# A change to a kernel

A Trainium2 kernel in Tile. Each change is traced through the code before it is run; then its result is given, and at the end why.

## The inputs

From the reference program:

~~~python
kernel_name = 'mk_xattn_ffn_d2_seqx_r4_06b957'
~~~

The reference program's inputs, by name, type and shape:

~~~text
x: float32 [4, 512, 512]
fside_BxS2xS2_0: float32 [4, 512, 512]
ctx_1024: float32 [4, 512, 256]
L0_ffn_lut: float32 [16]
L0_ffn_gate_idx: int32 [1376, 512]
L0_ffn_up_idx: int32 [1376, 512]
L0_ffn_down_idx: int32 [512, 1376]
L1_xattn_in_proj_w: float32 [512, 256]
L1_xattn_conv_w: float32 [512, 1, 4]
L1_xattn_conv_b: float32 [512]
L1_xattn_x_proj_w: float32 [48, 512]
L1_xattn_dt_proj_w: float32 [512, 16]
L1_xattn_dt_proj_b: float32 [512]
L1_xattn_A_log: float32 [512, 16]
L1_xattn_D: float32 [512]
L1_ffn_gate_w: float32 [512, 32]
L1_ffn_w_gate: float32 [32, 512, 192]
L1_ffn_w_up: float32 [32, 512, 192]
L1_ffn_w_down: float32 [32, 192, 512]
~~~

## The kernel

This version passes the check below. Parts that the changes do not touch are left out, as marked.

~~~python
# ... lines 1 to 5 stand in the diff
from concourse._compat import with_exitstack
from concourse.masks import make_identity, make_upper_triangular
F32 = mybir.dt.float32
BF16 = mybir.dt.bfloat16
F16 = mybir.dt.float16
I32 = mybir.dt.int32
U32 = mybir.dt.uint32
AF = mybir.ActivationFunctionType
ALU = mybir.AluOpType
AX = mybir.AxisListType
PSUM = bass.MemoryType.PSUM
DRAM = bass.MemoryType.DRAM
P = 128
NB = 4
S = 512
HID = 512
NT = NB * S // P
TPB = S // P
KH = HID // P
DC = 256
INTER = 1376
NLUT = 16
NIC = -(-INTER // P)
NST = 16
RANK = 16
NE = 32
# ... lines 32 to 40 stand in the diff
MAGIC = 12582912.0
class Kernel:
    def __init__(self, tc, t):
        self.tc, self.nc, self.t = tc, tc.nc, t
    def constants(self, ctx):
        nc, tc = self.nc, self.tc
        self.const = ctx.enter_context(tc.tile_pool(name="const", bufs=1))
        self.small = ctx.enter_context(tc.tile_pool(name="small", bufs=2))
        self.dram = ctx.enter_context(tc.tile_pool(name="dram", bufs=1, space=DRAM))
        c = self.const
        self.ident = c.tile([P, P], F32, name="ident")
        make_identity(nc, self.ident)
        self.identb = c.tile([P, P], BF16, name="identb")
        nc.vector.tensor_copy(self.identb, self.ident)
        self.magic = c.tile([P, 1], F32, name="magic")
        nc.vector.memset(self.magic, MAGIC)
        self.half = c.tile([P, 4], F32, name="half")
        nc.vector.memset(self.half, 0.5)
        self.mhalf = c.tile([P, 4], F32, name="mhalf")
        nc.vector.memset(self.mhalf, -0.5)
        self.x = c.tile([P, NT, HID], F32, name="x")
    def banks(self, ctx, **bufs):
        self.bufs = bufs
        self.ps = ctx.enter_context(self.tc.tile_pool(name="ps", bufs=2, space=PSUM))
    def bank(self, tag, name, dtype=F32):
        return self.ps.tile([P, 512], dtype, tag=tag, name=name, bufs=self.bufs[tag])
    def layernorm(self, dst, src, n):
# ... lines 68 to 74 left out
        nc.vector.tensor_scalar(rs, mv[:, :, 1], LN_EPS, None, ALU.add)
        nc.gpsimd.tensor_tensor(rs, rs, self.mhalf[:, :n], ALU.pow)
        for i in range(n):
            nc.vector.tensor_scalar(
                dst[:, i, :], src[:, i, :], mv[:, i, 0:1], rs[:, i : i + 1], ALU.subtract, ALU.mult
            )
    def column_absmax(self, rows, n, width, name):
        nc = self.nc
        am = self.small.tile([P, KH], F32, tag=f"am_{name}", name=f"am_{name}")
        for k in range(width // P):
            pt = self.bank("t", "pt_am")
            for i in range(n):
                nc.tensor.transpose(pt[:, i * P : (i + 1) * P], rows[:, i, k * P : (k + 1) * P], self.ident)
            nc.vector.tensor_reduce(am[:, k : k + 1], pt[:, : n * P], AX.X, ALU.max, apply_absolute_value=True)
        return am
    def smoothing(self, am_x, am_w, nk):
# ... lines 91 to 95 left out
        nc.vector.scalar_tensor_tensor(s[:, :nk], am_x[:, :nk], Q_EPS, inv[:, :nk], ALU.max, ALU.mult)
# ... lines 97 to 100 left out
    def along_free(self, col, nk, name):
        pt = self.bank("t", f"pt_{name}")
        for k in range(nk):
            self.nc.tensor.matmul(
                pt[:, k * P : (k + 1) * P],
                lhsT=col[:, k : k + 1].to_broadcast([P, P]),
                rhs=self.ident,
# ... lines 108 to 110 left out
        return pt
    def quantize(self, pool, rows, n, width, col, name):
        nc = self.nc
        nk = width // P
        bc = self.along_free(col, nk, f"col_{name}")
        nc.vector.tensor_tensor(
            rows, rows, bc[:, :width].unsqueeze(1).to_broadcast([P, n, width]), ALU.mult
# ... lines 118 to 120 left out
        nc.vector.tensor_reduce(sc, rows, AX.X, ALU.max, apply_absolute_value=True)
        nc.vector.tensor_scalar(sc, sc, Q_EPS, 1.0 / QMAX, ALU.max, ALU.mult)
        nc.vector.reciprocal(iv, sc)
        for i in range(n):
            nc.scalar.activation(
                rows[:, i, :], rows[:, i, :], AF.Identity, bias=self.magic, scale=iv[:, i : i + 1]
            )
        q = pool.tile([P, n, width], BF16, tag="q", name=f"q_{name}")
        nc.vector.tensor_scalar(q, rows, MAGIC, None, ALU.subtract)
        qT = pool.tile([P, nk, n * P], BF16, tag=f"qT_{name}", name=f"qT_{name}", bufs=1)
        for k in range(nk):
            pt = self.bank("t", "pt_q", BF16)
            for i in range(n):
                nc.tensor.transpose(pt[:, i * P : (i + 1) * P], q[:, i, k * P : (k + 1) * P], self.identb)
            nc.scalar.copy(qT[:, k, :], pt[:, : n * P])
        return qT, sc
    def scales_row(self, pool, sc, name):
        row = pool.tile([P, TPB * P], F32, tag="sc_row", name=f"row_{name}", bufs=1)
        self.nc.scalar.copy(row, self.along_free(sc, TPB, name))
        return row
    def smooth_quant(self, ap, b):
# ... lines 142 to 144 left out
        w = ap.tile([P, TPB, HID], F32, tag="w", name="w", bufs=1)
        nc.sync.dma_start(out=w, in_=t["fside"][b].rearrange("(i p) d -> p i d", p=P))
        dw = ap.tile([P, TPB, DC], F32, tag="dw", name="dw")
        nc.sync.dma_start(out=dw, in_=t["ctx"][b].rearrange("(i p) d -> p i d", p=P))
        yield
        xn = ap.tile([P, TPB, HID], F32, tag="xn", name="xn", bufs=1)
        self.layernorm(xn, xb, TPB)
        am_x = self.column_absmax(xn, TPB, HID, "x")
        yield
        am_w = self.column_absmax(w, TPB, HID, "w")
        am_d = self.column_absmax(dw, TPB, DC, "d")
        yield
        s, inv = self.smoothing(am_x, am_w, KH)
        xT, x_sc = self.quantize(ap, xn, TPB, HID, inv, "x")
        yield
        wT, w_sc = self.quantize(ap, w, TPB, HID, s, "w")
        yield
        w_row = self.scales_row(ap, w_sc, "w")
        a = ap.tile([P, TPB, DC], F32, tag="a", name="a", bufs=1)
        for i in range(TPB):
            ph = self.bank("m", "ph")
            for k in range(KH):
                nc.tensor.matmul(
                    ph, lhsT=xT[:, k, i * P : (i + 1) * P], rhs=wT[:, k, :], start=k == 0, stop=k == KH - 1
                )
            h = ap.tile([P, HID], F32, tag="h", name="h")
            nc.vector.scalar_tensor_tensor(h, ph, x_sc[:, i : i + 1], w_row, ALU.mult, ALU.mult)
            nc.scalar.activation(a[:, i, :], h[:, :DC], AF.Silu)
            nc.vector.tensor_tensor(a[:, i, :], a[:, i, :], h[:, DC:], ALU.mult)
            yield
# ... lines 175 to 177 left out
        yield
        dT, d_sc = self.quantize(ap, dw, TPB, DC, s, "d")
        yield
        d_row = self.scales_row(ap, d_sc, "d")
        for i in range(TPB):
            po = self.bank("m", "po")
            for k in range(DC // P):
                nc.tensor.matmul(
                    po, lhsT=aT[:, k, i * P : (i + 1) * P], rhs=dT[:, k, :], start=k == 0, stop=k == DC // P - 1
# ... lines 187 to 191 left out
    def lut_tables(self, c, wp):
# ... lines 193 to 195 left out
        self.wd = wp.tile([P, NIC, HID], F32, name="wd")
# ... lines 197 to 199 left out
        nc.gpsimd.iota(pi, pattern=[[0, 2]], base=0, channel_multiplier=1)
# ... lines 201 to 217 left out
        nc.gpsimd.iota(ci, pattern=[[1, 32]], base=0, channel_multiplier=0)
        cf = c.tile([P, 32], F32, name="lut_cf")
        nc.vector.tensor_copy(cf, ci)
        part = c.tile([P, 4], BF16, name="lut_part")
        parts = c.tile([P, 3, 4], F32, name="lut_parts")
# ... lines 223 to 236 left out
        for k in range(NIC):
            rows = min(P, INTER - k * P)
            jobs.append((self.wd[:rows, k, :], "down_idx", k * P, rows, 0, HID, HID))
        self.jobs = []
        for i, job in enumerate(jobs):
            _, name, r0, rows, a, n, _ = job
# ... lines 243 to 247 left out
    def lut_weights(self, pool, jobs):
        nc = self.nc
        for sc, (dst, _, _, rows, a, n, step) in jobs:
# ... lines 251 to 256 left out
            pt = [self.bank("yd"[i], f"pw{i}") for i in range(n // step)]
            for g in range(4):
                oh = pool.tile([P, 4 * INTER // 2], BF16, tag="oh", name="oh")
# ... lines 260 to 276 left out
    def lut_ffn(self, bp, b):
        nc = self.nc
        W = 2 * P
        for hb in range(TPB // 2):
            xb = self.x[:, b * TPB + 2 * hb : b * TPB + 2 * hb + 2, :]
            xn = bp.tile([P, 2, HID], F32, tag="xn", name="xn", bufs=1)
            self.layernorm(xn, xb, 2)
            xT = bp.tile([P, KH, W], F32, tag="xT", name="xT", bufs=1)
            for k in range(0, KH, 2):
                pt = self.bank("t", "pt_x")
                for kk in range(2):
                    for i in range(2):
                        nc.tensor.transpose(
                            pt[:, kk * W + i * P : kk * W + (i + 1) * P],
                            xn[:, i, (k + kk) * P : (k + kk + 1) * P],
                            self.ident,
                        )
                nc.scalar.copy(xT[:, k : k + 2, :], pt.rearrange("p (k w) -> p k w", k=2))
            yield
            h = bp.tile([P, NIC, W], F32, tag="h", name="h", bufs=1)
            for c in range(NIC):
                m = min(P, INTER - c * P)
                pg = self.bank("m", "pgu")
                for j, w in enumerate((self.wg, self.wu)):
                    for k in range(KH):
                        nc.tensor.matmul(
                            pg[:m, j * W : (j + 1) * W],
                            lhsT=w[:, k, c * P : c * P + m],
                            rhs=xT[:, k, :],
# ... lines 306 to 308 left out
                g = bp.tile([P, W], F32, tag="g", name="g")
                nc.scalar.activation(g[:m, :], pg[:m, :W], AF.Tanh, scale=0.5)
                nc.vector.scalar_tensor_tensor(g[:m, :], g[:m, :], 1.0, pg[:m, :W], ALU.add, ALU.mult)
                nc.vector.scalar_tensor_tensor(h[:m, c, :], g[:m, :], 0.5, pg[:m, W:], ALU.mult, ALU.mult)
                yield
            for i in range(2):
                po = self.bank("t", "po_f")
                for c in range(NIC):
                    m = min(P, INTER - c * P)
                    nc.tensor.matmul(
                        po,
                        lhsT=h[:m, c, i * P : (i + 1) * P],
                        rhs=self.wd[:m, c, :],
                        start=c == 0,
                        stop=c == NIC - 1,
                    )
                nc.vector.tensor_tensor(xb[:, i, :], xb[:, i, :], po, ALU.add)
                yield
    def scan_weights(self, mp):
        nc, t = self.nc, self.t
        self.in_w = mp.tile([P, DC // P, HID], F32, name="in_w", bufs=1)
        nc.sync.dma_start(out=self.in_w, in_=t["in_w"].rearrange("(k p) e -> p k e", p=P))
        self.xp_w = mp.tile([P, KH, RANK + 2 * NST], F32, name="xp_w", bufs=1)
        nc.sync.dma_start(out=self.xp_w, in_=t["xp_w"].rearrange("(k p) e -> p k e", p=P))
        self.dt_w = mp.tile([RANK, HID], F32, name="dt_w", bufs=1)
        nc.sync.dma_start(out=self.dt_w, in_=t["dt_w"])
        self.conv_w = mp.tile([P, KH, 4], F32, name="conv_w", bufs=1)
        nc.sync.dma_start(out=self.conv_w, in_=t["conv_w"])
        self.vecs = mp.tile([P, 3, KH], F32, name="vecs", bufs=1)
        for i, v in enumerate(("conv_b", "dt_b", "D")):
            nc.sync.dma_start(out=self.vecs[:, i, :], in_=t[v])
        nc.vector.tensor_scalar(self.conv_w, self.conv_w, 0.5, None, ALU.mult)
        nc.vector.tensor_scalar(self.vecs[:, 0, :], self.vecs[:, 0, :], 0.5, None, ALU.mult)
        self.A = mp.tile([P, KH, NST], F32, name="A", bufs=1)
        nc.sync.dma_start(out=self.A, in_=t["A_log"])
        nc.scalar.activation(self.A, self.A, AF.Exp)
        nc.vector.tensor_scalar(self.A, self.A, -1.0, None, ALU.mult)
        self.xdbl = self.dram.tile([NB, 3, NST, S], F32, name="xdbl")
    def scan(self, mp, b):
        nc, t = self.nc, self.t
        conv_b, dt_b, skip = (self.vecs[:, i, :] for i in range(3))
        cT = mp.tile([P, DC // P, S], F32, tag="sz", name="cT", bufs=1)
        nc.sync.dma_start(out=cT, in_=t["ctxT"][b].rearrange("(k p) l -> p k l", p=P))
        u = mp.tile([P, KH, S], F32, tag="u", name="u", bufs=1)
        for e in range(KH):
            pi = self.bank("d", "pi")
# ... lines 355 to 358 left out
            xin = mp.tile([P, S + 3], F32, tag="dBu", name="xin", bufs=3)
            nc.gpsimd.memset(xin[:, :3], 0.0)
            nc.scalar.copy(xin[:, 3:], pi)
            acc = mp.tile([P, S], F32, tag="sc", name="acc", bufs=3)
            nc.scalar.activation(
                acc, pi, AF.Identity, bias=conv_b[:, e : e + 1], scale=self.conv_w[:, e, 3:4]
            )
            for j in (2, 1, 0):
                nc.vector.scalar_tensor_tensor(
                    acc, xin[:, j : j + S], self.conv_w[:, e, j : j + 1], acc, ALU.mult, ALU.add
                )
            nc.scalar.activation(u[:, e, :], acc, AF.Tanh)
            nc.vector.scalar_tensor_tensor(u[:, e, :], u[:, e, :], 1.0, acc, ALU.add, ALU.mult)
            yield
        px = self.bank("d", "px")
        nx = RANK + 2 * NST
        for e in range(KH):
            nc.tensor.matmul(px[:nx, :], lhsT=self.xp_w[:, e, :], rhs=u[:, e, :], start=e == 0, stop=e == KH - 1)
        xd = mp.tile([nx, S], F32, tag="xd", name="xd", bufs=1)
        nc.scalar.copy(xd, px[:nx, :])
        nc.sync.dma_start(out=self.xdbl[b].rearrange("g n l -> (g n) l"), in_=xd)
        dt = mp.tile([P, KH, S], F32, tag="dt", name="dt", bufs=1)
        dtu = mp.tile([P, KH, S], F32, tag="dtu", name="dtu", bufs=1)
        lost = mp.tile([P, KH, S], F32, tag="sz", name="lost", bufs=1)
        for e in range(KH):
            pd = self.bank("d", "pd")
# ... lines 385 to 388 left out
            nc.vector.tensor_scalar(dt[:, e, :], pd, dt_b[:, e : e + 1], 0.0, ALU.add, ALU.max)
        nc.scalar.activation(dtu, dtu, AF.Exp, scale=-1.0)
        nc.vector.tensor_scalar(lost, dtu, 1.0, -1.0, ALU.add, ALU.add)
        nc.vector.tensor_tensor(lost, dtu, lost, ALU.subtract)
        nc.scalar.activation(dtu, dtu, AF.Ln, bias=1.0)
        nc.vector.tensor_tensor(dtu, dtu, lost, ALU.add)
        nc.vector.tensor_tensor(dt, dt, dtu, ALU.add)
        nc.gpsimd.tensor_tensor(dtu, dt, u, ALU.mult)
        yield
        py = [None] * KH
        width = self.bufs["y"]
        for e0 in range(0, KH, width):
            for e in range(e0, e0 + width):
                py[e] = self.bank("y", f"py{e}")
            for n in range(NST):
                bc = mp.tile([P, 2, S], F32, tag="bc", name="bc", bufs=3)
                nc.sync.dma_start(out=bc, in_=self.xdbl[b, 1:3, n, :].partition_broadcast(P))
                for e in range(e0, e0 + width):
                    st = self.bank("d", "st")
                    nc.scalar.activation(st, dt[:, e, :], AF.Exp, scale=self.A[:, e, n : n + 1])
                    dBu = mp.tile([P, S], F32, tag="dBu", name="dBu", bufs=3)
                    nc.gpsimd.tensor_tensor(dBu, dtu[:, e, :], bc[:, 0, :], ALU.mult)
                    nc.vector.tensor_tensor_scan(st, st, dBu, 0.0, ALU.mult, ALU.add)
                    sc = mp.tile([P, S], F32, tag="sc", name="sc", bufs=3)
                    nc.vector.tensor_tensor(sc, st, bc[:, 1, :], ALU.mult)
                    nc.tensor.matmul(py[e], lhsT=self.ident, rhs=sc, start=n == 0, stop=n == NST - 1)
                    yield
            for e in range(e0, e0 + width):
                nc.vector.scalar_tensor_tensor(
                    u[:, e, :], u[:, e, :], skip[:, e : e + 1], py[e], ALU.mult, ALU.add
                )
        self.scanned = u
    def gate(self, mp, b):
        nc = self.nc
        xb = self.x[:, b * TPB : (b + 1) * TPB, :]
        sz = mp.tile([P, TPB, HID], F32, tag="sz", name="sz", bufs=1)
        self.layernorm(sz, xb, TPB)
        th = mp.tile([P, KH, S], F32, tag="dt", name="th", bufs=1)
        nc.scalar.activation(th, sz, AF.Tanh, scale=0.5)
        nc.vector.scalar_tensor_tensor(sz, th, 1.0, sz, ALU.add, ALU.mult)
        for e in range(KH):
            y = self.scanned[:, e, :]
            nc.vector.scalar_tensor_tensor(y, sz[:, e, :], 0.5, y, ALU.mult, ALU.mult)
            pt = self.bank("d", "pt_y")
            for i in range(TPB):
# ... lines 434 to 445 stand in the diff
        self.ones = c.tile([P, P], BF16, name="ones", bufs=1)
        nc.vector.memset(self.ones, 1.0)
        def iota(n, step, base, mult, name):
            i = c.tile([P, n], I32, name=f"{name}_i", bufs=1)
            nc.gpsimd.iota(i, pattern=[[step, n]], base=base, channel_multiplier=mult)
            f = c.tile([P, n], F32, name=name, bufs=1)
# ... lines 452 to 488 stand in the diff
            xT = rp.tile([P, KH * P], F32, tag="xT", name="xT_r", bufs=1)
            nc.scalar.copy(xT, pt)
            for k in range(KH):
                nc.tensor.matmul(
                    pl[:, i * NE : (i + 1) * NE],
                    lhsT=xT[:, k * P : (k + 1) * P],
                    rhs=self.gate_w[:, k, :],
                    start=k == 0,
                    stop=k == KH - 1,
                )
            yield
        def tl(shape, dtype, name):
            return rp.tile(shape, dtype, tag=name, name=name, bufs=1)
        G = TPB * NE
        pr = tl([P, TPB, NE], F32, "pr")
        m = tl([P, TPB], F32, "mx")
        logits = pl[:, :G].rearrange("p (i e) -> p i e", i=TPB)
        nc.vector.tensor_reduce(m, logits, AX.X, ALU.max)
        nc.vector.tensor_tensor(pr, logits, m.unsqueeze(2).to_broadcast([P, TPB, NE]), ALU.subtract)
        nc.scalar.activation(pr, pr, AF.Exp)
# ... lines 509 to 515 stand in the diff
            nc.vector.max_index(sel[:, i, :], top[:, i, :], pr[:, i, :])
        nc.vector.tensor_reduce(m, top, AX.X, ALU.add)
        nc.vector.reciprocal(m, m)
# ... lines 519 to 542 stand in the diff
            nc.tensor.matmul(pp[:, i * NE : (i + 1) * NE], lhsT=self.ones, rhs=seen, start=False, stop=True)
            nc.vector.tensor_tensor(seen, seen, mask[:, i, :], ALU.add)
        oh4 = oh.rearrange("p (i k) e -> p i k e", i=TPB)
        pos = pp[:, :G].rearrange("p (i e) -> p i e", i=TPB)
        nc.vector.tensor_tensor(oh4, oh4, pos.unsqueeze(2).to_broadcast([P, TPB, TOPK, NE]), ALU.mult)
# ... lines 548 to 705 stand in the diff
def weave(*streams):
    streams = [[0, n, g] for g, n in streams]
    while streams:
        s = min(streams, key=lambda s: s[0] / s[1])
        s[0] += 1
        if next(s[2], StopIteration) is StopIteration:
            streams.remove(s)
@with_exitstack
# ... lines 714 to 719 stand in the diff
        bp = ffn.enter_context(tc.tile_pool(name="bp", bufs=2, side="right"))
        first = k.lut_ffn(bp, 0)
        with tc.tile_pool(name="ap", bufs=2) as ap, tc.tile_pool(name="lp", bufs=2) as lp:
            k.lut_tables(wp, wp)
            sq = [k.smooth_quant(ap, b) for b in range(NB)]
            half = 2 * KH
            weave((sq[0], 18), (k.lut_weights(lp, k.jobs[:half]), 4 * half))
            weave((sq[1], 18), (k.lut_weights(lp, k.jobs[half : 2 * half]), 4 * half), (islice(first, 6), 7))
# ... lines 728 to 759 stand in the diff
        return v.reshape(KH, P, *v.shape[1:]).swapaxes(0, 1)
    a = {
        "x": i["x"],
        "fside": i["fside_BxS2xS2_0"],
        "ctx": i["ctx_1024"],
        "ctxT": i["ctx_1024"].transpose(0, 2, 1),
        "lut": i["L0_ffn_lut"],
        "gate_idx": i["L0_ffn_gate_idx"].T,
        "up_idx": i["L0_ffn_up_idx"].T,
        "down_idx": i["L0_ffn_down_idx"].T,
        "in_w": i["L1_xattn_in_proj_w"].T,
        "conv_w": col(i["L1_xattn_conv_w"][:, 0, :]),
        "conv_b": col(i["L1_xattn_conv_b"]),
        "xp_w": i["L1_xattn_x_proj_w"].T,
        "dt_w": i["L1_xattn_dt_proj_w"].T,
        "dt_b": col(i["L1_xattn_dt_proj_b"]),
        "A_log": col(i["L1_xattn_A_log"]),
        "D": col(i["L1_xattn_D"]),
        "gate_w": i["L1_ffn_gate_w"],
# ... lines 779 to 783 left out
def kernel(**inputs):
    import concourse.bacc as bacc
    from concourse.bass_utils import run_bass_kernel_spmd
    nc = bacc.Bacc("TRN2", target_bir_lowering=False, num_devices=1)
    arrays = _layouts(inputs)
    t = {
        n: nc.dram_tensor(f"in_{n}", a.shape, mybir.dt.from_np(a.dtype), kind="ExternalInput").ap()
        for n, a in arrays.items()
    }
    t["out"] = nc.dram_tensor("out_0", (NB, S, HID), F32, kind="ExternalOutput").ap()
# ... lines 794 to 797 left out
~~~

## The check

Each version is built for the chip and then run in the instruction-level simulator with its race detector on. The run must end, and the outputs must be finite and agree with the reference within bounds. A version can fail by a data race, a semaphore race, a deadlock, NaN or inf, wrong values, a read of memory that it has not written, or a refusal by the build. The simulator fills memory that was never written with NaN and refuses most reads of bytes that still belong to an earlier tile. Tile gives a tile its slot at its first write; tiles of one tag take their slots in the order in which the code first writes them, while other ready work may be reordered; a deadlock over slots is found when the kernel is built.

## Change 1, to the kernel above

~~~diff
--- before.py
+++ after.py
@@ -1,5 +1,5 @@
 from contextlib import ExitStack
-from itertools import islice
+from itertools import chain, islice
 import concourse.bass as bass
 import concourse.tile as tile
 from concourse import mybir
@@ -32,9 +32,11 @@
 TOPK = 8
 EI = 192
 CAP = 2 * (NB * S * TOPK // NE)
-SB = CAP // P
-GROUPS = (((0, 1, 2), 448), ((3,), 192))
-CHAINS = 4
+SLOTS = 576
+EARLY = 12
+ROOM = (448, 192)
+CHAINS = 8
+ROW = HID + NE
 LN_EPS = 1e-5
 Q_EPS = 1e-6
 QMAX = 127.0
@@ -434,12 +436,13 @@
                 nc.tensor.transpose(pt[:, i * P : (i + 1) * P], y[:, i * P : (i + 1) * P], self.ident)
             xe = xb[:, :, e * P : (e + 1) * P]
             nc.vector.tensor_tensor(xe, xe, pt.rearrange("p (i d) -> p i d", i=TPB), ALU.add)
+            yield
     def routing_constants(self, rp):
         nc, t = self.nc, self.t
         c = rp
         self.gate_w = c.tile([P, KH, NE], F32, name="gate_w", bufs=1)
         nc.sync.dma_start(out=self.gate_w, in_=t["gate_w"].rearrange("(k p) e -> p k e", p=P))
-        tri = c.tile([P, P], F32, tag="xn", name="tri", bufs=1)
+        tri = c.tile([P, P], F32, tag="xn", name="tri", bufs=2)
         make_upper_triangular(nc, tri, 1.0, diag=False)
         self.tri = c.tile([P, P], BF16, name="trib", bufs=1)
         nc.vector.tensor_copy(self.tri, tri)
@@ -452,37 +455,49 @@
             nc.vector.tensor_copy(f, i)
             return f
         self.i_e = iota(NE, 1, 0, 0, "i_e")
-        self.i_tok = iota(NT, P, 0, 1, "i_tok")
-        self.seen = [c.tile([P, NE], BF16, name=f"seen{g}", bufs=1) for g in range(3)]
+        self.i_tok = iota(NT, P, 1, 1, "i_tok")
+        row = iota(1, 0, 0, 1, "i_row")
+        self.chosen = c.tile([P, NT, TOPK], F32, name="chosen", bufs=1)
+        self.xln = self.dram.tile([NB * S + 1, ROW], F32, name="xln")
+        zero = c.tile([P, 2 * HID], F32, tag="oh", name="zero", bufs=1)
+        nc.vector.memset(zero, 0.0)
+        nc.sync.dma_start(out=self.xln[0:1, :], in_=zero[0:1, :ROW])
+        self.sums = [self.dram.tile([NB * S + 2 * P, HID], F32, name=f"sums{i}") for i in range(2)]
+        self.kept = self.dram.tile([NB * S, HID], F32, name="kept")
+        self.spare = c.tile([P, 2], F32, name="spare", bufs=1)
+        nc.vector.tensor_scalar(self.spare[:, 0:1], row, float(NE * SLOTS), None, ALU.add)
+        nc.vector.tensor_scalar(self.spare[:, 1:2], row, float(NE * CAP), None, ALU.add)
+        self.no_row = c.tile([P, 1], F32, name="no_row", bufs=1)
+        nc.vector.tensor_scalar(self.no_row, row, float(NB * S + 1), None, ALU.add)
+        self.tables = [
+            [self.dram.tile([NE * n + P, 1], F32, name=f"table{n}_{g}_{j}") for j in range(chains)]
+            for g, (n, chains) in enumerate(((SLOTS, CHAINS), (SLOTS, CHAINS), (CAP, CHAINS // 2)))
+        ]
+        self.clear(zero, self.tables[0] + self.tables[1], SLOTS)
+        self.more_p = c.tile([P, 1], F32, name="more_p", bufs=1)
+        nc.vector.memset(self.more_p, 0.0)
+        self.seen = [c.tile([P, NE], BF16, name=f"seen{g}", bufs=1) for g in range(2)]
         for seen in self.seen:
             nc.vector.memset(seen, 0.0)
-        self.chosen = c.tile([P, NT, TOPK], F32, name="chosen", bufs=1)
-        self.gates = c.tile([P, NT, TOPK], F32, name="gates", bufs=1)
-        self.slots = c.tile([P, NT, TOPK], I32, name="slots", bufs=1)
-        self.xln = [
-            self.dram.tile([n * S, HID], F32, name=f"xln{g}")
-            for g, n in enumerate((*(len(batches) for batches, _ in GROUPS), NB))
-        ]
-        zero = c.tile([NE, CAP], F32, tag="zero", name="zero", bufs=1)
-        nc.vector.memset(zero, 0.0)
-        self.tables, self.ybuf = [], []
-        for g, n in enumerate((*(n for _, n in GROUPS), CAP)):
-            tables = [self.dram.tile([NE * n, 1], F32, name=f"table{g}_{j}") for j in range(CHAINS)]
-            for table in tables:
-                nc.sync.dma_start(out=table.rearrange("(e n) o -> e (n o)", n=n), in_=zero[:, :n])
-            self.tables.append(tables)
-            self.ybuf.append(self.dram.tile([NE * n, HID], F32, name=f"ybuf{g}"))
+    def clear(self, zero, tables, n):
+        nc = self.nc
+        for table in tables:
+            nc.sync.dma_start(out=table[: NE * n].rearrange("(e n) o -> e (n o)", n=n), in_=zero[:NE, :n])
+        for s in self.sums:
+            nc.sync.dma_start(
+                out=s.rearrange("(a p) d -> p a d", p=P),
+                in_=zero[:, :HID].unsqueeze(1).to_broadcast([P, NT + 2, HID]),
+            )
     def route(self, rp, b):
         nc = self.nc
         t0 = b * TPB
-        group = next(g for g, (batches, _) in enumerate(GROUPS) if b in batches)
-        first = GROUPS[group][0][0] * TPB
         pl = self.bank("t", "pl")
         for i in range(TPB):
-            xn = rp.tile([P, 1, HID], F32, tag="xn", name="xn_r", bufs=1)
+            xn = rp.tile([P, 1, HID], F32, tag="xn", name="xn_r", bufs=2)
             self.layernorm(xn, self.x[:, t0 + i : t0 + i + 1, :], 1)
-            r0 = (t0 - first + i) * P
-            nc.sync.dma_start(out=self.xln[group][r0 : r0 + P, :], in_=xn[:, 0, :])
+            r0 = 1 + (t0 + i) * P
+            nc.sync.dma_start(out=self.xln[r0 : r0 + P, :HID], in_=xn[:, 0, :])
+            nc.sync.dma_start(out=self.kept[r0 - 1 : r0 - 1 + P, :], in_=self.x[:, t0 + i, :])
             pt = self.bank("t", "pt_r")
             for k in range(KH):
                 nc.tensor.transpose(pt[:, k * P : (k + 1) * P], xn[:, 0, k * P : (k + 1) * P], self.ident)
@@ -509,7 +524,7 @@
         nc.vector.tensor_reduce(m, pr, AX.X, ALU.add)
         nc.vector.reciprocal(m, m)
         nc.vector.tensor_tensor(pr, pr, m.unsqueeze(2).to_broadcast([P, TPB, NE]), ALU.mult)
-        top = self.gates[:, t0 : t0 + TPB, :]
+        top = tl([P, TPB, TOPK], F32, "top")
         sel = tl([P, TPB, TOPK], U32, "sel")
         for i in range(TPB):
             nc.vector.max(top[:, i, :], pr[:, i, :])
@@ -519,24 +534,40 @@
         nc.vector.tensor_tensor(top, top, m.unsqueeze(2).to_broadcast([P, TPB, TOPK]), ALU.mult)
         nc.vector.tensor_copy(self.chosen[:, t0 : t0 + TPB, :], sel)
         yield
-        yield from self.place(rp, b, group, GROUPS[group][1], first)
-    def place(self, rp, b, g, n, first):
+        last = b == NB - 1
+        if last:
+            nc.vector.memset(self.seen[0][:, :EARLY], 0.0)
+        oh = self.one_hot(rp, b)
+        w = tl([P, TPB, NE], F32, "pr")
+        ow = tl([P, TPB * TOPK, NE], F32, "ow")
+        nc.vector.tensor_tensor(
+            ow, oh, top.rearrange("p i k -> p (i k)").unsqueeze(2).to_broadcast([P, TPB * TOPK, NE]), ALU.mult
+        )
+        nc.vector.tensor_reduce(w, ow.rearrange("p (i k) e -> p i e k", i=TPB), AX.X, ALU.add)
+        r0 = 1 + t0 * P
+        nc.sync.dma_start(
+            out=self.xln[r0 : r0 + S, HID:].rearrange("(i p) e -> p i e", p=P), in_=w
+        )
+        yield from self.place(rp, b, oh, self.seen[0], self.tables[last], SLOTS, (ROOM[last], SLOTS))
+    def one_hot(self, rp, b):
+        oh = rp.tile([P, TPB * TOPK, NE], F32, tag="oh", name="oh", bufs=1)
+        chosen = self.chosen[:, b * TPB : (b + 1) * TPB, :].rearrange("p i k -> p (i k)")
+        self.nc.vector.tensor_tensor(
+            oh,
+            chosen.unsqueeze(2).to_broadcast([P, TPB * TOPK, NE]),
+            self.i_e.unsqueeze(1).to_broadcast([P, TPB * TOPK, NE]),
+            ALU.is_equal,
+        )
+        return oh
+    def place(self, rp, b, oh, seen, tables, n, room):
         nc = self.nc
         t0 = b * TPB
         G = TPB * NE
         def tl(shape, dtype, name):
             return rp.tile(shape, dtype, tag=name, name=name, bufs=1)
         chosen = self.chosen[:, t0 : t0 + TPB, :].rearrange("p i k -> p (i k)")
-        oh = tl([P, TPB * TOPK, NE], F32, "oh")
-        nc.vector.tensor_tensor(
-            oh,
-            chosen.unsqueeze(2).to_broadcast([P, TPB * TOPK, NE]),
-            self.i_e.unsqueeze(1).to_broadcast([P, TPB * TOPK, NE]),
-            ALU.is_equal,
-        )
         mask = tl([P, TPB, NE], BF16, "mask")
         nc.vector.tensor_reduce(mask, oh.rearrange("p (i k) e -> p i e k", i=TPB), AX.X, ALU.max)
-        seen = self.seen[g]
         pp = self.bank("t", "pp")
         for i in range(TPB):
             nc.tensor.matmul(pp[:, i * NE : (i + 1) * NE], lhsT=self.tri, rhs=mask[:, i, :], start=True, stop=False)
@@ -548,158 +579,208 @@
         sl = tl([P, TPB * TOPK], F32, "sl")
         nc.vector.tensor_reduce(sl, oh, AX.X, ALU.add)
         yield
-        if n == CAP:
-            gates = self.gates[:, t0 : t0 + TPB, :].rearrange("p i k -> p (i k)")
-            nc.vector.scalar_tensor_tensor(gates, sl, float(n), gates, ALU.is_lt, ALU.mult)
-        nc.vector.tensor_scalar(sl, sl, float(n - 1), None, ALU.min)
+        over = tl([P, TPB * TOPK], F32, "over")
+        nc.vector.tensor_scalar(
+            over, chosen, float(EARLY), float(room[0] - room[1]), ALU.is_lt, ALU.mult
+        )
+        nc.vector.scalar_tensor_tensor(over, sl, float(-room[1]), over, ALU.add, ALU.is_ge)
+        most = tl([P, 1], F32, "most")
+        nc.vector.tensor_reduce(most, over, AX.X, ALU.max)
+        nc.vector.tensor_tensor(self.more_p, self.more_p, most, ALU.max)
         nc.vector.scalar_tensor_tensor(sl, chosen, float(n), sl, ALU.mult, ALU.add)
-        nc.vector.tensor_copy(self.slots[:, t0 : t0 + TPB, :].rearrange("p i k -> p (i k)"), sl)
+        spare = self.spare[:, int(n == CAP) :][:, 0:1]
+        nc.vector.scalar_tensor_tensor(over, sl, spare, over, ALU.subtract, ALU.mult)
+        nc.vector.tensor_tensor(sl, sl, over, ALU.subtract)
+        to = tl([P, TPB, TOPK], I32, "to")
+        nc.vector.tensor_copy(to.rearrange("p i k -> p (i k)"), sl)
         for i in range(TPB):
             for k in range(TOPK):
                 nc.gpsimd.indirect_dma_start(
-                    out=self.tables[g][k % CHAINS],
-                    out_offset=bass.IndirectOffsetOnAxis(ap=self.slots[:, t0 + i, k : k + 1], axis=0),
-                    in_=self.i_tok[:, t0 - first + i : t0 - first + i + 1],
+                    out=tables[k % len(tables)],
+                    out_offset=bass.IndirectOffsetOnAxis(ap=to[:, i, k : k + 1], axis=0),
+                    in_=self.i_tok[:, t0 + i : t0 + i + 1],
                     in_offset=None,
                 )
             yield
-    def slot_tokens(self, rp, g, n):
-        nc = self.nc
-        nb = -(-n // P)
-        pt = self.bank("t", "pt_s")
-        loaded = []
-        for j, table in enumerate(self.tables[g]):
-            rows = rp.tile([NE, n], F32, tag=("xn", "xT")[j % 2] if n <= HID else "zero", name="rows", bufs=1)
-            nc.sync.dma_start(out=rows, in_=table.rearrange("(e n) o -> e (n o)", n=n))
-            if j == 0:
-                total = rp.tile([NE, n], F32, tag="oh", name="total", bufs=1)
-                nc.vector.tensor_copy(total, rows)
-            else:
-                nc.vector.tensor_tensor(total, total, rows, ALU.add)
+    def table_sum(self, ep, rp, tables, n, e0, e1, m, name):
+        nc = self.nc
+        nb = -(-m // P)
+        ne = e1 - e0
+        pt = self.bank("t", f"pt_{name}")
+        rows = []
+        per = KH * SLOTS // m
+        for a in range(0, len(tables), per):
+            group = tables[a : a + per]
+            r = ep.tile([ne, len(group), m], F32, tag="exT", name=f"rows_{name}")
+            for i, table in enumerate(group):
+                nc.sync.dma_start(
+                    out=r[:, i, :],
+                    in_=table[e0 * n : e1 * n].rearrange("(e n) o -> e (n o)", n=n)[:, :m],
+                )
+                rows.append(r[:, i, :])
         for j in range(nb):
-            m = min(P, n - j * P)
-            nc.tensor.transpose(pt[:m, j * NE : (j + 1) * NE], total[:, j * P : j * P + m], self.ident[:NE, :NE])
-        tokens = rp.tile([P, nb, NE], I32, tag="tokens", name="tokens", bufs=2)
-        for j in range(nb):
-            m = min(P, n - j * P)
-            nc.vector.tensor_copy(tokens[:m, j, :], pt[:m, j * NE : (j + 1) * NE])
-        return tokens
+            w = min(P, m - j * P)
+            for i, r in enumerate(rows):
+                nc.tensor.matmul(
+                    pt[:w, j * ne : (j + 1) * ne],
+                    lhsT=r[:, j * P : j * P + w],
+                    rhs=self.ident[:ne, :ne],
+                    start=i == 0,
+                    stop=i == len(rows) - 1,
+                )
+        return pt[:, : nb * ne].rearrange("p (j e) -> p j e", j=nb)
+    def slot_tokens(self, rp, tok, m, name):
+        nc = self.nc
+        _, nb, ne = tok.shape
+        tokens = rp.tile([P, nb, ne], I32, tag=f"tokens_{name}", name="tokens", bufs=1)
+        to_f = rp.tile([P, nb, ne], F32, tag="to_f", name="to_f", bufs=1)
+        to = rp.tile([P, nb, ne], I32, tag=f"to_{name}", name="to", bufs=1)
+        for a, z, w in ((0, m // P, P), (m // P, nb, m % P)):
+            if a == z:
+                continue
+            t, f = tok[:w, a:z, :], to_f[:w, a:z, :]
+            nc.vector.tensor_copy(tokens[:w, a:z, :], t)
+            nc.vector.tensor_scalar(f, t, 0.0, self.no_row[:w, :], ALU.is_equal, ALU.mult)
+            nc.vector.tensor_tensor(f, f, t, ALU.add)
+            nc.vector.tensor_copy(to[:w, a:z, :], f)
+        return tokens, to
     def overflow(self, rp):
         nc = self.nc
         pc = self.bank("t", "pc")
-        over = rp.tile([P, NE], F32, tag="over", name="over", bufs=1)
-        for g, (_, n) in enumerate(GROUPS):
-            nc.tensor.matmul(pc[:, g * NE : (g + 1) * NE], lhsT=self.ones, rhs=self.seen[g], start=True, stop=True)
-        for g, (_, n) in enumerate(GROUPS):
-            at = pc[:, g * NE : (g + 1) * NE]
-            if g:
-                nc.vector.scalar_tensor_tensor(over, at, float(n), over, ALU.is_gt, ALU.max)
-            else:
-                nc.vector.tensor_scalar(over, at, float(n), None, ALU.is_gt)
-        most = rp.tile([P, 1], F32, tag="most", name="most", bufs=1)
-        nc.vector.tensor_reduce(most, over, AX.X, ALU.max)
+        flag = rp.tile([P, 1], BF16, tag="flag", name="flag", bufs=1)
+        nc.vector.tensor_copy(flag, self.more_p)
+        nc.tensor.matmul(pc[:, :1], lhsT=self.ones, rhs=flag, start=True, stop=True)
         self.more = rp.tile([P, 1], I32, tag="more", name="more", bufs=1)
-        nc.vector.tensor_copy(self.more, most)
+        nc.vector.tensor_scalar(self.more, pc[:, :1], 0.0, None, ALU.is_gt)
     def expert_buffers(self, ep):
         nc = self.nc
-        self.ed = [ep.tile([P, 2, HID], F32, name=f"ed{i}", bufs=1) for i in range(2)]
-        self.eh = [ep.tile([P, 2, HID], F32, name=f"eh{i}", bufs=1) for i in range(2)]
-        for i in range(2):
-            nc.vector.memset(self.ed[i][: P // 2, 1, :], 0.0)
-            nc.gpsimd.memset(self.eh[i][: P // 2, 1, :], 0.0)
+        self.ed = [ep.tile([P, 2, HID], F32, name=f"ed{i}", bufs=1) for i in range(3)]
+        self.eh = [ep.tile([P, 2, SLOTS], F32, name=f"eh{i}", bufs=1) for i in range(2)]
+        for b in self.ed + self.eh:
+            nc.gpsimd.memset(b[: P // 2, 1, :], 0.0)
         self.turn = 0
-    def expert(self, ep, e, g, tokens, lo, n, r0):
+    def expert(self, ep, e, at, col, n, sums):
         nc, t = self.nc, self.t
         R = EI - P
+        tokens, to, lo = at
         self.turn += 1
         w = ep.tile([P, KH, 2 * EI], F32, tag="egu", name="egu", bufs=3)
         up = t["w_up"][e].rearrange("(k p) i -> p k i", p=P)
         nc.sync.dma_start(out=w[:, :, :EI], in_=t["w_gate"][e].rearrange("(k p) i -> p k i", p=P))
         nc.sync.dma_start(out=w[:, :, EI : 2 * P], in_=up[:, :, P:])
         nc.sync.dma_start(out=w[:, :, 2 * P :], in_=up[:, :, :P])
-        wd = self.ed[self.turn % 2]
+        wd, h = self.ed[self.turn % 3], self.eh[self.turn % 2]
         nc.sync.dma_start(out=wd[:, 0, :], in_=t["w_down"][e, :P, :])
         nc.sync.dma_start(out=wd[P - R :, 1, :], in_=t["w_down"][e, P:, :])
-        xT = ep.tile([P, KH, HID], F32, tag="exT", name="exT")
         blocks = [(b, min(P, n - b)) for b in range(0, n, P)]
+        rows = []
         for j, (b, m) in enumerate(blocks):
-            xg = ep.tile([P, HID], F32, tag="xg", name="xg", bufs=6)
+            xg = ep.tile([P, ROW], F32, tag="xg", name="xg", bufs=10)
             nc.gpsimd.indirect_dma_start(
                 out=xg[:m, :],
                 out_offset=None,
-                in_=self.xln[g],
-                in_offset=bass.IndirectOffsetOnAxis(ap=tokens[:m, lo // P + j, e : e + 1], axis=0),
-            )
+                in_=self.xln,
+                in_offset=bass.IndirectOffsetOnAxis(ap=tokens[:m, lo + j, col : col + 1], axis=0),
+            )
+            rows.append(xg)
+        yield
+        xT = ep.tile([P, KH, SLOTS], F32, tag="exT", name="exT")
+        gates = ep.tile([P, len(blocks)], F32, tag="gates", name="gates", bufs=3)
+        for j, (xg, (b, m)) in enumerate(zip(rows, blocks)):
             pt = self.bank("t", "pt_g")
             for k in range(KH):
                 nc.tensor.transpose(pt[:, k * m : (k + 1) * m], xg[:m, k * P : (k + 1) * P], self.ident[:m, :m])
-            nc.scalar.copy(xT[:, :, b : b + m], pt[:, : KH * m].rearrange("p (k w) -> p k w", k=KH))
-        yield
-        pg = []
-        for i in range(3):
-            pg.append(self.bank("g", f"pg{i}"))
-            for k in range(KH):
-                nc.tensor.matmul(
-                    pg[i][:, :n],
-                    lhsT=w[:, k, i * P : (i + 1) * P],
-                    rhs=xT[:, k, :n],
-                    start=k == 0,
-                    stop=k == KH - 1,
-                )
-        h = self.eh[self.turn % 2]
-        for dst, gate, up in (
-            (h[:, 0, :n], pg[0][:, :n], pg[2][:, :n]),
-            (h[P - R :, 1, :n], pg[1][:R, :n], pg[1][P - R :, :n]),
-        ):
-            nc.scalar.activation(dst, gate, AF.Tanh, scale=0.5)
-            nc.vector.scalar_tensor_tensor(dst, dst, 1.0, gate, ALU.add, ALU.mult)
-            nc.vector.scalar_tensor_tensor(dst, dst, 0.5, up, ALU.mult, ALU.mult)
+            copy = nc.vector.tensor_copy if j % 2 else nc.scalar.copy
+            copy(xT[:, :, b : b + m], pt[:, : KH * m].rearrange("p (k w) -> p k w", k=KH))
+            nc.scalar.copy(gates[:m, j : j + 1], xg[:m, HID + e : HID + e + 1])
+        yield
+        parts = 1 + (n > HID)
+        hs = n // parts
+        for z in range(0, n, hs):
+            pg = []
+            for i in range(3):
+                pg.append(self.bank("g", f"pg{i}"))
+                for k in range(KH):
+                    nc.tensor.matmul(
+                        pg[i][:, :hs],
+                        lhsT=w[:, k, i * P : (i + 1) * P],
+                        rhs=xT[:, k, z : z + hs],
+                        start=k == 0,
+                        stop=k == KH - 1,
+                    )
+            for dst, gate, up in (
+                (h[:, 0, z : z + hs], pg[0][:, :hs], pg[2][:, :hs]),
+                (h[P - R :, 1, z : z + hs], pg[1][:R, :hs], pg[1][P - R :, :hs]),
+            ):
+                nc.scalar.activation(dst, gate, AF.Tanh, scale=0.5)
+                nc.vector.scalar_tensor_tensor(dst, dst, 1.0, gate, ALU.add, ALU.mult)
+                nc.vector.scalar_tensor_tensor(dst, dst, 0.5, up, ALU.mult, ALU.mult)
         yield
         for j, (b, m) in enumerate(blocks):
             po = self.bank("t", "po_e")
             for k in range(2):
                 nc.tensor.matmul(po[:m, :], lhsT=h[:, k, b : b + m], rhs=wd[:, k, :], start=k == 0, stop=k == 1)
             y = ep.tile([P, HID], F32, tag="ey", name="ey", bufs=4)
-            copy = nc.vector.tensor_copy if j % 2 else nc.scalar.copy
-            copy(y[:m, :], po[:m, :])
-            nc.sync.dma_start(out=self.ybuf[g][r0 + b : r0 + b + m, :], in_=y[:m, :])
-        yield
-    def combine(self, ep, i, ybuf):
-        nc = self.nc
-        o = ep.tile([P, HID], F32, tag="o", name="o", bufs=2)
-        for k in range(TOPK):
-            y = ep.tile([P, HID], F32, tag="yg", name="yg", bufs=5)
+            if j % 2:
+                nc.vector.tensor_scalar(y[:m, :], po[:m, :], gates[:m, j : j + 1], None, ALU.mult)
+            else:
+                nc.scalar.activation(y[:m, :], po[:m, :], AF.Copy, scale=gates[:m, j : j + 1])
             nc.gpsimd.indirect_dma_start(
-                out=y,
-                out_offset=None,
-                in_=ybuf,
-                in_offset=bass.IndirectOffsetOnAxis(ap=self.slots[:, i, k : k + 1], axis=0),
-            )
-            nc.vector.scalar_tensor_tensor(
-                o, y, self.gates[:, i, k : k + 1], o if k else self.x[:, i, :], ALU.mult, ALU.add
-            )
+                out=sums[j % len(sums)],
+                out_offset=bass.IndirectOffsetOnAxis(ap=to[:m, lo + j, col : col + 1], axis=0),
+                in_=y[:m, :],
+                in_offset=None,
+                compute_op=ALU.add,
+            )
+        yield
+    def pipeline(self, experts):
+        experts = list(experts)
+        for e in experts[:2]:
+            next(e)
+        next(experts[0])
+        for i, e in enumerate(experts):
+            if i + 2 < len(experts):
+                next(experts[i + 2])
+            next(e)
             yield
-        nc.sync.dma_start(out=self.t["out"].rearrange("b (i p) d -> p (b i) d", p=P)[:, i, :], in_=o)
-    def experts(self, ep, g, tokens):
-        n = GROUPS[g][1]
-        for e in range(NE):
-            yield from self.expert(ep, e, g, tokens, 0, n, e * n)
-    def combines(self, ep, g):
-        for b in GROUPS[g][0]:
-            for i in range(TPB):
-                yield from self.combine(ep, b * TPB + i, self.ybuf[g])
-    def in_full(self, rp, ep):
-        for g, (batches, _) in enumerate(GROUPS):
-            r0 = batches[0] * S
-            self.nc.sync.dma_start(out=self.xln[2][r0 : r0 + len(batches) * S, :], in_=self.xln[g])
+            if i + 1 < len(experts):
+                next(experts[i + 1])
+            next(e)
+            yield
+    def add_sums(self, tp, i, out):
+        nc = self.nc
+        for a in range(0, NT, 2):
+            s = tp.tile([P, 2, HID], F32, tag="acc", name="acc")
+            r0 = 1 + a * P
+            nc.sync.dma_start(
+                out=s, in_=self.sums[i][r0 : r0 + 2 * P, :].rearrange("(i p) d -> p i d", p=P)
+            )
+            x = self.x[:, a : a + 2, :]
+            nc.vector.tensor_tensor(s if out else x, s, x, ALU.add)
+            if out:
+                nc.sync.dma_start(
+                    out=self.t["out"].rearrange("b (i p) d -> p (b i) d", p=P)[:, a : a + 2, :], in_=s
+                )
+            yield
+    def in_full(self, rp, ep, tp):
+        nc = self.nc
+        zero = rp.tile([P, 2 * HID], F32, tag="oh", name="zero", bufs=1)
+        nc.vector.memset(zero, 0.0)
+        self.clear(zero, self.tables[2], CAP)
+        nc.sync.dma_start(out=self.x, in_=self.kept.rearrange("(i p) d -> p i d", p=P))
         for b in range(NB):
-            run(self.place(rp, b, 2, CAP, 0))
-        tokens = self.slot_tokens(rp, 2, CAP)
-        for e in range(NE):
-            for lo in range(0, CAP, HID):
-                run(self.expert(ep, e, 2, tokens, lo, HID, e * CAP + lo))
-        for i in range(NT):
-            run(self.combine(ep, i, self.ybuf[2]))
+            run(self.place(rp, b, self.one_hot(rp, b), self.seen[1], self.tables[2], CAP, (CAP, CAP)))
+        for e0 in range(0, NE, NE // 2):
+            tok = self.table_sum(ep, rp, self.tables[2], CAP, e0, e0 + NE // 2, CAP, "f")
+            at = self.slot_tokens(rp, tok, CAP, "f")
+            run(
+                self.pipeline(
+                    self.expert(ep, e, (*at, lo // P), e - e0, HID, self.sums[:1])
+                    for e in range(e0, e0 + NE // 2)
+                    for lo in range(0, CAP, HID)
+                )
+            )
+        run(self.add_sums(tp, 0, True))
 def run(steps):
     for _ in steps:
         pass
@@ -714,6 +795,7 @@
 def tile_kernel(ctx: ExitStack, tc: tile.TileContext, t: dict):
     k = Kernel(tc, t)
     k.constants(ctx)
+    scan = ExitStack()
     with ExitStack() as ffn:
         k.banks(ffn, t=2, m=2, y=2, d=2)
         wp = ffn.enter_context(tc.tile_pool(name="wp", bufs=1, side="right"))
@@ -728,32 +810,63 @@
             weave((sq[2], 18), (k.lut_weights(lp, k.jobs[2 * half :]), 4 * NIC), (islice(first, NIC - 5), NIC - 4))
             weave((sq[3], 18), (first, NIC + 5))
         rp = ctx.enter_context(tc.tile_pool(name="rp", bufs=1))
-        mp = ctx.enter_context(tc.tile_pool(name="mp", bufs=2))
+        mp = scan.enter_context(tc.tile_pool(name="mp", bufs=2))
         k.scan_weights(mp)
         k.routing_constants(rp)
-        for b in range(NB - 1):
-            streams = [(k.scan(mp, b), KH + 1 + KH * NST), (k.lut_ffn(bp, b + 1), (TPB // 2) * (NIC + 3))]
+        steps = (TPB // 2) * (NIC + 3)
+        units = KH + 1 + KH * NST
+        for b in range(NB - 2):
+            streams = [(k.scan(mp, b), units), (k.lut_ffn(bp, b + 1), steps)]
             if b:
                 streams.append((k.route(rp, b - 1), 2 * (TPB + 1 + TPB)))
             weave(*streams)
-            k.gate(mp, b)
-    k.banks(ctx, t=3, g=3, y=1, d=1)
-    ep = ctx.enter_context(tc.tile_pool(name="ep", bufs=2, side="right"))
-    k.expert_buffers(ep)
-    run(k.route(rp, NB - 2))
-    tokens = k.slot_tokens(rp, 0, GROUPS[0][1])
-    def last():
-        yield from k.scan(mp, NB - 1)
-        k.gate(mp, NB - 1)
-        yield from k.route(rp, NB - 1)
-    weave((k.experts(ep, 0, tokens), 3 * NE), (last(), 2 * (KH + 1 + KH * NST + 10)))
-    tokens = k.slot_tokens(rp, 1, GROUPS[1][1])
+            run(k.gate(mp, b))
+        ffn_ = k.lut_ffn(bp, NB - 1)
+        weave(
+            (k.scan(mp, NB - 2), units),
+            (islice(ffn_, steps // 2), steps // 2),
+            (k.route(rp, NB - 3), 2 * (TPB + 1 + TPB)),
+        )
+        weave((chain(k.gate(mp, NB - 2), k.route(rp, NB - 2)), TPB + 2 + 2 * TPB), (ffn_, steps - steps // 2))
+    with scan:
+        k.banks(scan, t=2, g=3, y=1, d=2)
+        ep = ctx.enter_context(tc.tile_pool(name="ep", bufs=2, side="right"))
+        k.expert_buffers(ep)
+        tok = k.table_sum(ep, rp, k.tables[0], SLOTS, 0, EARLY, ROOM[0], "a")
+        at = k.slot_tokens(rp, tok, ROOM[0], "a")
+        tok = k.table_sum(ep, rp, k.tables[0], SLOTS, EARLY, NE, SLOTS, "u")
+        part = rp.tile([P, *tok.shape[1:]], F32, name="part")
+        nc = tc.nc
+        nc.vector.tensor_copy(part[:, : SLOTS // P, :], tok[:, : SLOTS // P, :])
+        nc.vector.tensor_copy(part[: SLOTS % P, SLOTS // P :, :], tok[: SLOTS % P, SLOTS // P :, :])
+        early = k.pipeline(k.expert(ep, e, (*at, 0), e, ROOM[0], k.sums) for e in range(EARLY))
+        last = chain(k.scan(mp, NB - 1), k.gate(mp, NB - 1), k.route(rp, NB - 1))
+        weave((early, 2 * EARLY), (last, units + 14))
+    k.banks(ctx, t=3, g=5)
+    tp = ctx.enter_context(tc.tile_pool(name="tp", bufs=6))
+    tok = k.table_sum(ep, rp, k.tables[1], SLOTS, EARLY, NE, SLOTS, "u")
+    nc.vector.tensor_tensor(part[:, : SLOTS // P, :], part[:, : SLOTS // P, :], tok[:, : SLOTS // P, :], ALU.add)
+    rest = part[: SLOTS % P, SLOTS // P :, :]
+    nc.vector.tensor_tensor(rest, rest, tok[: SLOTS % P, SLOTS // P :, :], ALU.add)
+    at = k.slot_tokens(rp, part, SLOTS, "u")
+    tok = k.table_sum(ep, rp, k.tables[1], SLOTS, 0, EARLY, ROOM[1], "b")
+    at_b = k.slot_tokens(rp, tok, ROOM[1], "b")
     k.overflow(rp)
-    weave((k.experts(ep, 1, tokens), 3 * NE), (k.combines(ep, 0), 3 * TPB * TOPK))
-    run(k.combines(ep, 1))
-    more = k.nc.values_load(k.more[0:1, 0:1], min_val=0, max_val=1)
+    calls = [(e, at, e - EARLY, SLOTS) for e in range(EARLY, NE)]
+    for e in range(EARLY):
+        calls.insert(2 * e + 1, (e, at_b, e, ROOM[1]))
+    alone = 4
+    both = len(calls) - alone
+    late = k.pipeline(
+        k.expert(ep, e, (*at, 0), col, n, k.sums if i < both else k.sums[:1])
+        for i, (e, at, col, n) in enumerate(calls)
+    )
+    run(islice(late, 2 * both))
+    weave((late, 2 * alone), (k.add_sums(tp, 1, False), NT // 2))
+    run(k.add_sums(tp, 0, True))
+    more = nc.values_load(k.more[0:1, 0:1], min_val=0, max_val=1)
     with tc.If(more):
-        k.in_full(rp, ep)
+        k.in_full(rp, ep, tp)
 def _layouts(i):
     import numpy as np
     def col(v):
~~~

### Trace

1. Hunks in order.
   - Constants: SLOTS=576, EARLY=12, ROOM=(448,192), CHAINS=8, ROW=544.
   - `gate` yields per column.
   - `routing_constants`: row-1-based tokens, one `xln`, two DRAM `sums`, `kept`, three table groups, `more_p`, tag "oh" shared by `zero`.
   - `route`: writes `xln` twice and `kept`; `top`, `ow`, `w` in rp.
   - `place`: over-room slots go to spare rows.
   - `table_sum`, `slot_tokens`, `overflow`: matmul sums, two index tiles, a flag.
   - `expert`, `pipeline`: four stages; scatter with `compute_op=ALU.add`.
   - `add_sums`, `in_full`, `tile_kernel`: new order, pools and PSUM bank counts.

2. Sizes of cleared memory. CAP = 2*(2048*8/32) = 1024. `zero` is [128,1024], so `zero[:NE, :n]` covers 576 and 1024, and `zero[0:1, :ROW]` covers 544. `sums` has 2304 = 18*128 rows, and the broadcast names NT+2 = 18. `oh` is [P,32,32], also 1024 words, so the tag is even. Spare table rows stay uncleared, but `table[e0 * n : e1 * n]` never reads them.

3. Slot arithmetic. For b=0 and e=3, `over` starts as 448-576 = -128, then `sl - 576 >= -128` means sl>=448. For e=20 the test is sl>=576. For b=3 and e=3 it is -384, so sl>=192. Then `sl - (sl - spare)*over` gives spare = 18432+p, within 18432+128 rows. In a full run spare is 32768+p. Can one scatter repeat an index? Each partition is another token, so real slots differ, and spare differs by p. No repetition.

4. `seen[0]` across batches. `memset(self.seen[0][:, :EARLY], 0.0)` runs before batch 3's `place`, so early experts restart at 0 in tables[1], while experts 12..31 continue past their earlier count. `part` takes the sum of tables[0] before batch 3, and the end adds tables[1] on top. The positions are disjoint, so each sum is one token number. Consistent.

5. `table_sum`. `per` is 2304//m: m=448 gives 5 (2240 words of 2304), m=576 gives 4, m=192 gives 12, m=1024 gives 2. At most two groups are live on "exT", which has 2 bufs. PSUM columns: 4*12=48, 5*20=100, 2*12=24, 8*16=128. Does the next j's `start` spoil the previous group in that bank? The Trainium skill's PSUM page says `first_mm` clears bits, not data; the earlier group has already stopped, so its values stay. K=12 against `ident[:12,:12]` is legal, and the integers up to 2048 survive the sum.

6. Partial blocks. For 576, `slot_tokens` runs (0,4,128) and (4,5,64); for 448, (0,3,128) and (3,4,64); for 1024 the second is skipped. `part` is copied only in those same regions. Each VectorE operation has at most one PSUM tensor; `no_row` is a pointer scalar in SBUF. Nothing unwritten is touched.

7. Gather and scatter. Empty slots gather row 0, zeroed across all 544 columns. Tokens reach row 2048 of 2049. Gate columns come from `w`, written to `xln[r0 : r0 + S, HID:]` for every batch, before its tokens are placed. Empty slots scatter to 2049+p, at most 2176, below 2304. One block names each token once per expert, and padding rows differ by p, so the DMA page's duplicate warning is not met. That page also warns that overlapping accumulates lose additions unless the earlier semaphore is awaited. Here both accumulates name the whole DRAM tile `sums[j % len(sums)]`, so the framework's access tracking orders them. Alternation merely leaves two independent streams.

8. The pipeline by hand. Start: e0 and e1 stage 0, e0 stage 1. i=0: e2 stage 0, e0 stage 2, yield, e1 stage 1, e0 stage 3, yield. With five blocks each, e1 and e2 hold 10 `xg`, equal to bufs=10. egu holds e0, e1, e2 in 3. `ed[turn % 3]` is reloaded for e3 only after e0's stage 3 in code order. `eh[turn % 2]` alternates. Last i: no further starts. Four yields match four `next` calls, so no StopIteration leaks.

9. n=576 splits into hs=288 twice, six pg tiles on g=5. Does a sixth wait on itself? The first three are consumed before the second half's matmuls depend on anything, so they free. Banks: 2+3+1+2 = 8, then 3+5 = 8. With t=2, `pl` is held through route's blocks while the other slot rotates through transposes and copies whose inputs come earlier. No cycle.

10. Late order. calls has 20+12 = 32; both=28. `islice(late, 56)` ends after expert 27's stage 3; only then are sums[1] rows read, and calls 28..31 use `k.sums[:1]`. The generator expression binds its own `at`. The early one expands `(*at, 0)` at its first step inside weave, before `at` changes. `scan` closes mp and its PSUM before the new banks and `tp`.

11. Scale operands: `activation(..., AF.Copy, scale=gates[:m, j : j + 1])` is a [P,1] pointer, which the ScalarE page allows for scale; the odd blocks use VectorE with PSUM input. `flag` and `ones` are both BF16. `more` becomes 0 or 1.

12. Space, expert phase in bytes per partition.
   - const: 512+256+96+32768 = 33632.
   - mp: weights 7296, four 8192 tiles 32768, dBu 6240, sc 6144, xd 2048, bc 12288 = 66784.
   - rp as printed: about 21440, with xn 4096, oh 4096, ow 4096, xT 2048 the largest.
   - ep: ed 12288, eh 9216, egu 18432, exT 18432, xg 21760, ey 8192, gates 96 = 88416.
   
   Sum 210272. The limit is about 208 KiB, leaving about 2,500 for `small` and unseen tags. The `small` tiles seen hold tens of bytes each. The lines that would finish this sum are left out. tp's 24576 falls inside mp's freed 66784.

13. Conditional path: `kept` restores x, tables[2] and sums are cleared inside, seen[1] is still zero, and 16 experts in two 512 pieces use `lo // P` = 0 and 4. Coherent.

14. Forecast: no certain fault was found. The riskiest access is the accumulating scatter into `sums`, closed by unique rows within each DMA and tracked whole-tile ordering between DMAs. The thin space margin, about 2.5 KB before hidden tiles, is the main remaining doubt. The version is expected to pass.

Verdict before the run: it passes the check (chance of passing: 75 in 100).

### Result

The version deadlocked.

~~~text
DeadlockException: Deadlock detected!
Tile to_15355 (needed by I-15359, InstTensorCopy from kernel.py::645) is waiting for a slot of tag 'to_f' of pool 'rp' (bufs=1); all of that tag's slots are held by to_f_15354.
Tile gates_15793 (needed by I-15800, InstTensorCopy from kernel.py::695) is waiting for a slot of tag 'gates' (without tag= or offset=, a tile's tag is its name) of pool 'ep' (bufs=3); all of that tag's slots are held by gates_15478, gates_15583, gates_15688.
Tile ey_15615 (needed by I-15616, InstActivation from kernel.py::727) is waiting for a slot of tag 'ey' (without tag= or offset=, a tile's tag is its name) of pool 'ep' (bufs=4); all of that tag's slots are held by ey_15510, ey_15518, ey_15526, ey_15534.
Tile xg_15763 (needed by I-15766, InstDMACopy from kernel.py::679) is waiting for a slot of tag 'xg' (without tag= or offset=, a tile's tag is its name) of pool 'ep' (bufs=10); all of that tag's slots are held by xg_15545, xg_15549, xg_15553, xg_15557, xg_15650, xg_15654, xg_15658, xg_15662, xg_15755, xg_15759.
Tile po_e_15636 (needed by I-15637, InstMatmult from kernel.py::722) is waiting for a slot of tag 't' of pool 'ps' (bufs=3); all of that tag's slots are held by po_e_15612, po_e_15620, po_e_15628.
Tile egu_15854 (needed by I-15855, InstDMACopy from kernel.py::669) is waiting for a slot of tag 'egu' (without tag= or offset=, a tile's tag is its name) of pool 'ep' (bufs=3); all of that tag's slots are held by egu_15539, egu_15644, egu_15749.
If the tiles on a line above must be live at the same time, raise bufs= for their tag or give some of them another tag.
  line 907, in kernel: with tile.TileContext(nc) as tc:
~~~

## Trying a fix

The first line names tag 'to_f' of pool 'rp', bufs=1. `slot_tokens` gives `to_f` the literal tag "to_f" and gives `to` the tag f"to_{name}". In `in_full` the change passes "f", so both tiles share one slot. `to_f` takes it first; `to` is first written by `nc.vector.tensor_copy(to[:w, a:z, :], f)`, which still reads `to_f`, so the slot can never be freed. Without `to` no scatter of `expert` can run; the lines on ey, gates, xg, po_e and egu follow from that. Names "a", "u" and "b" do not collide. A repair must give the two tiles different tags. Reusing "u" in `in_full` does so without a new slot; a fresh tag would add 512 bytes per partition where space is short.

~~~diff
--- before.py
+++ after.py
@@ -773,5 +773,5 @@
         for e0 in range(0, NE, NE // 2):
             tok = self.table_sum(ep, rp, self.tables[2], CAP, e0, e0 + NE // 2, CAP, "f")
-            at = self.slot_tokens(rp, tok, CAP, "f")
+            at = self.slot_tokens(rp, tok, CAP, "u")
             run(
                 self.pipeline(
~~~

`to` now takes tag "to_u" while `to_f` keeps its own slot. The earlier "u" indices are last used before the conditional block, and the second half waits only for the first half's experts. Tags tokens_u and to_u grow from 400 to 512 bytes per partition, but tokens_f of 512 disappears, a net saving of 288. A race in the accumulating scatters may have been hidden, so some doubt remains. Chance of passing: 77 in 100.

The patched version passed the check.

The run confirms the tag collision as the fault and shows no second one; it was not run on a chip. The patch cures the fault for the check and gives up no part of the change. "A repair must give the two tiles different tags" is too strong: the message also offers a larger `bufs=`. The saving of 288 bytes leaves out padding. The helper keeps both tag lines, so another caller passing "f" would collide again.

## Why change 1 failed

The deciding rules are in the message and the language: tiles of one tag share its `bufs` slots, and a tile takes its slot at its first write. A tile cannot give its slot to the result of the instruction that is reading it. Before the change, `slot_tokens` gave its result `tokens` a fixed tag of its own and `bufs=2`; its scratch tiles `rows` and `total` used the tags "xn", "xT", "zero" and "oh", so none of them shared a slot with the result.

On a chip. The build stops while the instructions are being ordered, so no program exists and nothing reaches a chip.

The trace in hindsight. Step 6 visited `slot_tokens` but traced only its row regions and operands, not its tags, and step 13 closed the conditional path with "Coherent." without expanding the tags its call makes. Both took the two tiles to have separate slots. Putting each of the four names into `f"tokens_{name}"` and `f"to_{name}"` would have shown the clash.

Step 12 raised the SBUF total, and step 14 carried it into the forecast as the main doubt. The build's message is about slots, not space; the figures of step 12 for `const`, `mp` and `ep` agree with the printed shapes. Its `rp` figure of about 21440 is 512 above the 20928 that the printed tags of the failing version give, and 512 bytes is the size of the `to` tile that shared a tag; the figure fits if that tile has a slot of its own.

Step 8's account of `xg`, `egu` and the four yields holds: the patched version keeps that rotation and passes. Step 9 checked for slot cycles, but only among PSUM tags.

To carry over. When a helper builds a tile tag from an argument, substitute every name its callers pass, including those inside conditional blocks, and compare the result with the fixed tags of the same pool. If two tags coincide, count the tiles of that tag that must be live at once, for example where one instruction reads the first tile and first writes the second; `bufs` must be at least that count.
